# Graph-attention layer with adjacency mask, feed-forward block and layer norms

A Trainium2 kernel in raw Bass, and a series of changes to it. Each change is traced through the code, then its result is given.

The kernel runs in three stages. The first projects `x` to K, Q and V two token blocks at a time, splits K and Q into `high` and `low` parts that the sync engine stores to DRAM, and keeps V in `v_sb`. The second walks (tile, head) units through a software pipeline written by `every_step`: the tensor engine makes scores in two PSUM banks, the vector engine adds the mask and takes maxima, the scalar engine exponentiates, and transposed weights are multiplied by V, while GpSimd converts adjacency tiles to masks. The third stage applies the output projection, the feed-forward block and both layer norms block by block. Hand-placed semaphores order the engines within each stage, with thresholds that are constants, loop expressions, or registers advanced by `wait_then_add` or `reg_alu`.

## The inputs

The reference program's inputs, by name, type and shape:

~~~text
x: float32 [4096, 256]
adj: int32 [4096, 4096]
L0_gnn_Wq: float32 [256, 256]
L0_gnn_bq: float32 [256]
L0_gnn_Wk: float32 [256, 256]
L0_gnn_bk: float32 [256]
L0_gnn_Wv: float32 [256, 256]
L0_gnn_bv: float32 [256]
L0_gnn_Wo: float32 [256, 256]
L0_gnn_bo: float32 [256]
L0_gnn_W1: float32 [1024, 256]
L0_gnn_b1: float32 [1024]
L0_gnn_W2: float32 [256, 1024]
L0_gnn_b2: float32 [256]
L0_gnn_ln1_g: float32 [256]
L0_gnn_ln1_b: float32 [256]
L0_gnn_ln2_g: float32 [256]
L0_gnn_ln2_b: float32 [256]
~~~

## The kernel

This version passes the check below. Parts that the changes do not touch are left out, as marked.

~~~python
import concourse.bass as bass
from concourse import mybir
from contextlib import ExitStack
def build_gnn_layer(nc, x, adj, Wq, bq, Wk, bk, Wv, bv, Wo, bo, W1, b1, W2, b2,
                    ln1_g, ln1_b, ln2_g, ln2_b, out):
    fp32, fp32r, bf16, i32 = (mybir.dt.float32, mybir.dt.float32r, mybir.dt.bfloat16, mybir.dt.int32)
    ALU, ACT, AX = mybir.AluOpType, mybir.ActivationFunctionType, mybir.AxisListType
    ds = bass.ds
    N, D = x.shape
    FF = W1.shape[0]
    P = 128
    BANK = 512
    HEADS, DK = 8, 32
    GROUP = P // DK
    GROUPS = HEADS // GROUP
    HALVES = 4
    KB = D // P
    FB = FF // P
    TILES = N // P
    SUB = BANK // P
    BLOCKS = N // BANK
    SCALE = float(DK) ** -0.5
    MASKED = -1.0e9 / SCALE
    LOWEST = -3.0e38
    EPS = 1e-5
    k_halves = nc.dram_tensor("k_halves", (HALVES, D, N), fp32, kind="Internal").ap()
    q_halves = nc.dram_tensor("q_halves", (HALVES, D, N), fp32, kind="Internal").ap()
    ctx_dram = nc.dram_tensor("ctx_rows", (N, D), fp32, kind="Internal").ap()
    def expected(eng):
        register = eng.alloc_register()
        eng.reg_mov(register, 0)
        return register
    def wait_then_add(eng, semaphore, register, step):
        eng.wait_ge(semaphore, register)
        eng.reg_alu(register, register, step, ALU.add)
    def allocators(stack):
        def sb(name, shape, dt=fp32):
            return stack.enter_context(nc.sbuf_tensor(name, shape, dt))
        def bank(name):
            return stack.enter_context(nc.psum_tensor(name, [P, BANK], fp32))
        def sem(name):
            return stack.enter_context(nc.semaphore(name))
        return sb, bank, sem
    def token_block(a, b):
        return a[ds(b * BANK, BANK), :].rearrange("(s p) d -> p s d", p=P)
    whole = ExitStack()
    with whole:
# ... lines 48 to 50 left out
        with ExitStack() as stage:
# ... lines 52 to 76 left out
            low_ready = sem("low_ready")
            halves_stored = [sem(f"halves_stored{i}") for i in range(2)]
            v_done = sem("v_done")
            v_ready = sem("v_ready")
            PAIRS = BLOCKS // 2
            STORES = 4 * HALVES
            block = stage.enter_context(nc.Block())
            @block.gpsimd
            def _(pool):
                nc.gpsimd.memset(ident[:, :], 0.0).then_inc(ident_zeroed, 1)
                pool.wait_ge(ident_zeroed, 1)
                nc.gpsimd.affine_select(out=ident[:, :], in_=ident[:, :], compare_op=ALU.not_equal,
                                        fill=1.0, base=0, pattern=[[-1, P]],
                                        channel_multiplier=1).then_inc(ident_ready, 1)
            @block.sync
            def _(sp):
                for rows, w in zip(w_rows, (Wk, Wq, Wv)):
                    sp.dma_start(rows[:, :, :], w.rearrange("(f p) d -> p f d", p=P)).then_inc(w_in, 16)
                with nc.allow_non_contiguous_dma(reason="two columns of biases"):
                    sp.dma_start(bias_k[:, :], bk.rearrange("(f p) -> p f", p=P)).then_inc(bias_in, 16)
                    sp.dma_start(bias_q[:, :], bq.rearrange("(f p) -> p f", p=P)).then_inc(bias_in, 16)
                for s in range(2):
                    sp.dma_start(bias_v[:, s, :], bv.partition_broadcast(P)).then_inc(bias_in, 16)
                high_next, low_next = expected(sp), expected(sp)
                sp.reg_mov(high_next, 1)
                sp.reg_mov(low_next, 1)
                with sp.Fori(0, PAIRS) as i:
                    for par in range(2):
                        sp.wait_ge(x_turned, 4 * i)
                        sp.dma_start(x_rows[par][:, :, :], token_block(x, 2 * i + par)).then_inc(x_in[par], 16)
                    for par in range(2):
                        cols = ds((2 * i + par) * BANK, BANK)
                        for o in range(4):
                            dst = (k_halves, q_halves)[o // KB]
                            rows = slice((o % KB) * P, (o % KB + 1) * P)
                            high_at = ((0, 2), (0, 1))[o // KB]
                            low_at = ((1, 3), (2, 3))[o // KB]
                            if o == 0:
                                wait_then_add(sp, high_ready, high_next, 1)
                            else:
                                sp.wait_ge(high_ready, high_next)
                            for r in high_at:
                                sp.dma_start(dst[r, rows, cols], high[par][o][:, :].bitcast(fp32)).then_inc(halves_stored[par], 16)
                            if o > 0:
                                sp.reg_alu(high_next, high_next, 1, ALU.add)
                            sp.wait_ge(low_ready, low_next)
                            for r in low_at:
                                sp.dma_start(dst[r, rows, cols], low[par][o][:, :].bitcast(fp32)).then_inc(halves_stored[par], 16)
                            sp.reg_alu(low_next, low_next, 1, ALU.add)
                for par in range(2):
                    sp.wait_ge(halves_stored[par], PAIRS * STORES * 16)
            @block.tensor
            def _(pe):
                pe.wait_ge(ident_ready, 1)
                pe.wait_ge(w_in, 48)
                for w in range(3):
                    if w == 2:
                        pe.wait_ge(w_copied, 1)
                    for c in range(KB):
                        for f in range(KB):
                            last = nc.tensor.transpose(w_ps[w % 2][:, c * D + f * P:c * D + (f + 1) * P],
                                                       w_rows[w][:, f, c * P:(c + 1) * P], ident[:, :])
                    last.then_inc(w_turned, 1)
                pe.wait_ge(w_copied, 3)
                with pe.Fori(0, PAIRS) as i:
                    for par in range(2):
                        pe.wait_ge(x_in[par], 16 * i + 16)
                        pe.wait_ge(x_copied, 4 * i + 2 * par)
                        for c in range(KB):
                            for s in range(SUB):
                                last = nc.tensor.transpose(x_ps[c][:, s * P:(s + 1) * P],
                                                           x_rows[par][:, s, c * P:(c + 1) * P], ident[:, :])
                            last.then_inc(x_turned, 1)
                        pe.wait_ge(x_copied, 4 * i + 2 * par + 2)
                        for o in range(4):
                            w, f = o // KB, o % KB
                            n = 8 * i + 4 * par + o
                            pe.wait_ge(low_ready, 8 * i if par == 0 and o < 2 else n - 1)
                            for c in range(KB):
                                last = nc.tensor.matmul(qk_ps[o % 2][:, :], w_cols[w][:, c, f * P:(f + 1) * P],
                                                        x_cols[par][:, c, :], start=(c == 0), stop=(c == KB - 1))
                            last.then_inc(qk_done, 1)
                        for k in range(2):
                            pe.wait_ge(v_ready, 4 * i + 2 * par)
                            for s in range(2):
                                for c in range(KB):
                                    last = nc.tensor.matmul(
                                        v_ps[k][:, s * D:(s + 1) * D],
                                        x_cols[par][:, c, (2 * k + s) * P:(2 * k + s + 1) * P],
                                        w_cols[2][:, c, :], start=(c == 0), stop=(c == KB - 1))
                            last.then_inc(v_done, 1)
            @block.scalar
            def _(act):
                for w in range(3):
                    act.wait_ge(w_turned, w + 1)
                    nc.scalar.activation(w_cols[w][:, :, :].rearrange("p c n -> p (c n)"), w_ps[w % 2][:, :],
                                         ACT.Copy).then_inc(w_copied, 1)
                act.wait_ge(bias_in, 64)
                with act.Fori(0, PAIRS) as i:
                    for par in range(2):
                        act.wait_ge(v_done, 4 * i)
                        for c in range(KB):
                            act.wait_ge(x_turned, 4 * i + 2 * par + c + 1)
                            nc.scalar.activation(x_cols[par][:, c, :], x_ps[c][:, :], ACT.Copy).then_inc(x_copied, 1)
                        act.wait_ge(halves_stored[par], 16 * STORES * i)
                        for o in range(4):
                            bias = (bias_k, bias_q)[o // KB]
                            act.wait_ge(qk_done, 8 * i + 4 * par + o + 1)
                            nc.scalar.activation(high[par][o][:, :], qk_ps[o % 2][:, :], ACT.Identity,
                                                 bias=bias[:, o % KB:o % KB + 1]).then_inc(high_ready, 1)
            @block.vector
            def _(dve):
                dve.wait_ge(bias_in, 64)
                with dve.Fori(0, PAIRS) as i:
                    for par in range(2):
                        dve.wait_ge(halves_stored[par], 16 * STORES * i)
                        for o in range(4):
                            bias = (bias_k, bias_q)[o // KB]
                            dve.wait_ge(high_ready, 8 * i + 4 * par + o + 1)
                            nc.vector.scalar_tensor_tensor(
                                out=low[par][o][:, :], in0=qk_ps[o % 2][:, :], scalar=bias[:, o % KB:o % KB + 1],
                                in1=high[par][o][:, :].bitcast(fp32), op0=ALU.add,
                                op1=ALU.subtract).then_inc(low_ready, 1)
                        for k in range(2):
                            dve.wait_ge(v_done, 4 * i + 2 * par + k + 1)
                            nc.vector.tensor_tensor(
                                v_sb[:, ds((2 * i + par) * SUB + 2 * k, 2), :],
                                v_ps[k][:, :].rearrange("p (s n) -> p s n", s=2), bias_v[:, :, :],
                                ALU.add).then_inc(v_ready, 1)
        with ExitStack() as stage:
            sb, bank, sem = allocators(stage)
            CHUNKS = N // BANK
            CONV = 1024
            CONVS = N // CONV
            SCORES, TURNS = 2, 4
            UNITS = TILES * HEADS
            STEPS = 8
# ... lines 214 to 258 left out
            DVE_GROUPS = (0, 4)
            ACT_GROUPS = tuple(c for c in range(CHUNKS) if c not in DVE_GROUPS)
            def wait_copied(eng, unit, c):
                if c in DVE_GROUPS:
                    eng.wait_ge(dve_copied, len(DVE_GROUPS) * unit + DVE_GROUPS.index(c) + 1)
                else:
                    eng.wait_ge(act_copied, len(ACT_GROUPS) * unit + ACT_GROUPS.index(c) + 1)
            def every_step(eng, step, ahead_of_loop=None):
                for u in range(2):
                    step(u, u, u)
                half = UNITS // GROUPS
                for g in range(GROUPS):
                    first = 2 if g == 0 else g * half + 2
                    for u in range(first, first + STEPS - 2 if g == 0 else first + 6):
                        step(u, u % STEPS, u)
                    start = g * half + STEPS
                    if ahead_of_loop:
                        ahead_of_loop(start)
                    with eng.Fori(0, (half - STEPS) // STEPS) as i:
                        for j in range(STEPS):
                            step(start + STEPS * i + j, j, None)
                    if g < GROUPS - 1:
                        for u in range((g + 1) * half, (g + 1) * half + 2):
                            step(u, u % STEPS, u)
                for u in range(UNITS, UNITS + 4):
                    step(u, u % STEPS, u)
            def has(u, lag):
                return not isinstance(u, int) or 0 <= u - lag < UNITS
            def group_of(n, lag):
                return 0 if n - lag < UNITS // GROUPS else 1
            block = stage.enter_context(nc.Block())
            @block.sync
            def _(sp):
                def load_k(g):
                    for h in range(GROUP):
                        if g:
                            sp.wait_ge(scored, CHUNKS * (g * UNITS // GROUPS - GROUP + h + 1))
                        rows = ds((g * GROUP + h) * DK, DK)
                        for r in range(HALVES):
                            sp.dma_start(k_stack[h][r * DK:(r + 1) * DK, :].bitcast(fp32), k_halves[r, rows, :]).then_inc(k_in[h], 16)
                adj_used_next = expected(sp)
                def load_tile(g, tg, par, first):
                    t = g * TILES + tg
                    if not first:
                        sp.wait_ge(scored, CHUNKS * GROUP * (t - 1))
                    for r in range(HALVES):
                        src = q_halves[r, g * P:(g + 1) * P, ds(tg * P, P)].rearrange("(h d) n -> d h n", d=DK)
                        sp.dma_start(q_stack[par][r * DK:(r + 1) * DK, :, :].bitcast(fp32), src).then_inc(q_in[par], 16)
                    if not (first and par == 0):
                        sp.wait_ge(mask_ready, t)
                    sp.dma_start(adj_diag[:, :], adj[ds(tg * P, P), ds(tg * P, P)]).then_inc(diag_in, 16)
                    for c in range(CONVS):
                        if not isinstance(t, int):
                            wait_then_add(sp, adj_used, adj_used_next, 1)
                        elif t > 0 or c >= 2:
                            sp.wait_ge(adj_used, CONVS * t + c - 1)
                        sp.dma_start(adj_part[c % 2][:, :],
                                     adj[ds(tg * P, P), c * CONV:(c + 1) * CONV]).then_inc(adj_in[c % 2], 16)
                for g in range(GROUPS):
                    if g == 0:
                        load_k(0)
                    for par in range(2):
                        load_tile(g, par, par, g == 0)
                    if g:
                        load_k(g)
                    sp.reg_mov(adj_used_next, CONVS * (g * TILES + 2) - 1)
                    with sp.Fori(1, TILES // 2) as i:
                        for par in range(2):
                            load_tile(g, 2 * i + par, par, False)
            @block.gpsimd
            def _(pool):
                added_next, ready_next, masked_next = expected(pool), expected(pool), expected(pool)
                adj_in_next = [expected(pool) for _ in range(2)]
                def convert_tile(g, tg, par, first):
                    t = g * TILES + tg
                    looped = not isinstance(t, int)
                    pool.wait_ge(diag_in, 16 * t + 16)
                    pool.wait_ge(diag_step, 3 * t + 1)
                    nc.gpsimd.tensor_tensor(adj_diag[:, :], adj_diag[:, :], ident_i[:, :],
                                            ALU.add).then_inc(diag_step, 1)
                    if looped:
                        wait_then_add(pool, mask_ready, ready_next, 1)
                        wait_then_add(pool, diag_step, added_next, 3)
                    else:
                        pool.wait_ge(diag_step, 3 * t + 2)
                        if t > 0:
                            pool.wait_ge(mask_ready, t)
                    nc.gpsimd.tensor_scalar(mask_diag[:, :], adj_diag[:, :], 0.0, MASKED, ALU.is_equal,
                                            ALU.mult).then_inc(diag_step, 1)
                    for c in range(CONVS):
                        if looped:
                            wait_then_add(pool, adj_in[c % 2], adj_in_next[c % 2], 16)
                            wait_then_add(pool, masked, masked_next,
                                          CHUNKS // CONVS if c < CONVS - 1
                                          else CHUNKS * GROUP - (CONVS - 1) * CHUNKS // CONVS)
                        else:
                            pool.wait_ge(adj_in[c % 2], 16 * (CONVS // 2) * t + 16 * (c // 2) + 16)
                            if t >= 2:
                                pool.wait_ge(masked, last_use(t) + (c + 1) * CHUNKS // CONVS)
                        nc.gpsimd.tensor_scalar(mask[par][:, c * CONV:(c + 1) * CONV], adj_part[c % 2][:, :],
                                                0.0, MASKED, ALU.is_equal, ALU.mult).then_inc(adj_used, 1)
                    pool.wait_ge(adj_used, CONVS * t + CONVS)
                    pool.wait_ge(diag_step, 3 * t + 3)
                    nc.gpsimd.tensor_copy(mask[par][:, ds(tg * P, P)], mask_diag[:, :]).then_inc(diag_step, 1)
                    pool.wait_ge(diag_step, 3 * t + 4)
                    pool.sem_inc(mask_ready, 1)
                def last_use(t):
                    return CHUNKS * (GROUP * (t - 1) - 1)
                for g in range(GROUPS):
                    for par in range(2):
                        convert_tile(g, par, par, g == 0)
                    t = g * TILES + 2
                    pool.reg_mov(ready_next, t)
                    pool.reg_mov(added_next, 3 * t + 2)
                    pool.reg_mov(masked_next, last_use(t) + CHUNKS // CONVS)
                    for k in range(2):
                        pool.reg_mov(adj_in_next[k], 16 * (CONVS // 2) * t + 16)
                    with pool.Fori(1, TILES // 2) as i:
                        for par in range(2):
                            convert_tile(g, 2 * i + par, par, False)
            @block.tensor
            def _(pe):
                def step(u, m, n):
                    h = m % GROUP
                    par = m // GROUP
                    for c in range(CHUNKS):
                        if has(u, 0):
                            if c == 0 and h == 0:
                                pe.wait_ge(q_in[par], 8 * (u - m) + 16 * HALVES)
                            if c == 0 and n is not None and n % (UNITS // GROUPS) < GROUP:
                                pe.wait_ge(k_in[h], 16 * HALVES * (group_of(n, 0) + 1))
                            if n is None or n > 0 or c >= SCORES:
                                pe.wait_ge(masked, CHUNKS * u + c - SCORES + 1)
                            nc.tensor.matmul(score_ps[c % SCORES][:, :], q_stack[par][:, h, :],
                                             k_stack[h][:, c * BANK:(c + 1) * BANK],
                                             start=True, stop=True).then_inc(scored, 1)
                        if has(u, 2):
                            v = u - 2
                            if c % (CHUNKS // 2) == 0:
                                pe.wait_ge(exped, 2 * v + c // (CHUNKS // 2) + 1)
                            if c >= TURNS:
                                wait_copied(pe, v, c - TURNS)
                            elif n is None or n > 2:
                                wait_copied(pe, v - 1, c + CHUNKS - TURNS)
                            for j in range(SUB):
                                kt = c * SUB + j
                                last = nc.tensor.transpose(turn_ps[c % TURNS][:, j * P:(j + 1) * P],
                                                           exps[(m - 2) % 4][:, kt * P:(kt + 1) * P], ident[:, :])
                            last.then_inc(turned, 1)
                        lag, gr = (2, c - 2) if c >= 2 else (3, c + CHUNKS - 2)
                        if has(u, lag):
                            v = u - lag
                            wait_copied(pe, v, gr)
                            if gr == 0:
                                if n is None or n > 2:
                                    pe.wait_ge(ctx_copied, v)
                            head = (m - lag) % GROUP
                            for j in range(SUB):
                                kt = gr * SUB + j
                                last = nc.tensor.matmul(
                                    ctx_ps[j * DK:(j + 1) * DK, 0:P],
                                    v_heads(n, lag, kt, head),
                                    turned_sb[gr % 4][:, j * P:(j + 1) * P],
                                    start=(gr == 0), stop=(gr == CHUNKS - 1), tile_position=(0, j * DK))
                            last.then_inc(weighed, 1)
                        if c == 4 and has(u, 3):
                            v = u - 3
                            pe.wait_ge(ctx_copied, v + 1)
                            if n is None or n > 3:
                                pe.wait_ge(normed, v)
                            nc.tensor.matmul(fold_ps[:, 0:DK], ctx_cols[:, :], fold[:, :],
                                             start=True, stop=True).then_inc(folded, 1)
                loop_group = [0]
                def v_heads(n, lag, kt, head):
                    g = group_of(n, lag) if n is not None else loop_group[0]
                    f = (g * GROUP + head) * DK
                    return v_sb[:, kt, f:f + DK]
                def counted(u, m, n):
                    if n is not None:
                        loop_group[0] = group_of(n, 0)
                    step(u, m, n)
                pe.wait_ge(fold_made, GROUP)
                every_step(pe, counted)
            @block.scalar
            def _(act):
                def step(u, m, n):
                    for half in range(2):
                        if has(u, 1):
                            v, b = u - 1, (m - 1) % 4
                            if half == 0:
                                act.wait_ge(max_ready, v + 1)
                            cols = slice(half * N // 2, (half + 1) * N // 2)
                            nc.scalar.activation(exps[b][:, cols], exps[b][:, cols], ACT.Exp,
                                                 bias=neg_max[:, b:b + 1], scale=SCALE,
                                                 accum_out=half_sums[:, b, half:half + 1]).then_inc(exped, 1)
                        if has(u, 2):
                            v = u - 2
                            for c in ACT_GROUPS:
                                if c // (CHUNKS // 2) != half:
                                    continue
                                act.wait_ge(turned, CHUNKS * v + c + 1)
                                if n is None or n > 2 or c >= 4:
                                    act.wait_ge(weighed, CHUNKS * v + c - 3)
                                nc.scalar.activation(turned_sb[c % 4][:, :], turn_ps[c % TURNS][:, :],
                                                     ACT.Copy).then_inc(act_copied, 1)
                    if m % GROUP == 3 and (n is None or n >= 7):
                        act.wait_ge(normed, u - 3)
                        par = ((m - 7) % STEPS) // GROUP
                        store(u - 7, n, par)
                def store(v, n, par):
                    g = group_of(n, 7) if n is not None else loop_group[0]
                    row = (v - g * (UNITS // GROUPS)) * (P // GROUP)
                    act.dma_start(ctx_dram[ds(row, P), g * P:(g + 1) * P],
                                  ctx_rows[par][:, :]).then_inc(ctx_stored[par], 16)
                loop_group = [0]
                def counted(u, m, n):
                    if n is not None:
                        loop_group[0] = group_of(n, 0)
                    step(u, m, n)
                every_step(act, counted)
                for par in range(2):
                    act.wait_ge(ctx_stored[par], 16 * TILES * GROUPS // 2)
            @block.vector
            def _(dve):
                nc.vector.tensor_copy(ident_i[:, :], ident[:, :]).then_inc(diag_step, 1)
                for j in range(GROUP):
                    nc.vector.tensor_copy(fold[j * DK:(j + 1) * DK, :],
                                          ident[j * DK:(j + 1) * DK, j * DK:(j + 1) * DK]).then_inc(fold_made, 1)
                scored_next = expected(dve)
                def step(u, m, n):
                    h, par = m % GROUP, m // GROUP
                    for c in range(CHUNKS):
                        if has(u, 0):
                            if c == 0:
                                if h == 0:
                                    dve.wait_ge(mask_ready, tile_count(u - m, par))
                                if n is None or n >= 4:
                                    dve.wait_ge(turned, CHUNKS * (u - 3))
                            if n is None:
                                wait_then_add(dve, scored, scored_next, 1)
                            else:
                                dve.wait_ge(scored, CHUNKS * u + c + 1)
                            cols = slice(c * BANK, (c + 1) * BANK)
                            nc.vector.tensor_tensor_reduce(
                                out=exps[m % 4][:, cols], in0=score_ps[c % SCORES][:, :], in1=mask[par][:, cols],
                                scale=1.0, scalar=LOWEST, op0=ALU.add, op1=ALU.max,
                                accum_out=part_max[:, m % 2, c:c + 1]).then_inc(masked, 1)
                        if c in DVE_GROUPS and has(u, 2):
                            v = u - 2
                            dve.wait_ge(turned, CHUNKS * v + c + 1)
                            if n is None or n > 2 or c >= 4:
                                dve.wait_ge(weighed, CHUNKS * v + c - 3)
                            nc.vector.tensor_copy(turned_sb[c % 4][:, :], turn_ps[c % TURNS][:, :]).then_inc(dve_copied, 1)
                        if c == 1 and has(u, 2):
                            v, b = u - 2, (m - 2) % 4
                            dve.wait_ge(exped, 2 * v + 2)
                            nc.vector.tensor_tensor(row_sum[:, b:b + 1], half_sums[:, b, 0:1],
                                                    half_sums[:, b, 1:2], ALU.add).then_inc(sum_found, 1)
                        if c == 3 and has(u, 2):
                            v, b = u - 2, (m - 2) % 4
                            dve.wait_ge(sum_found, v + 1)
                            nc.vector.reciprocal(inv_sum[:, b:b + 1], row_sum[:, b:b + 1]).then_inc(inv_ready, 1)
                        if c == 2 and has(u, 3):
                            v = u - 3
                            dve.wait_ge(weighed, CHUNKS * (v + 1))
                            if n is None or n > 3:
                                dve.wait_ge(folded, v)
                            nc.vector.tensor_copy(ctx_cols[:, :], ctx_ps[:, 0:P]).then_inc(ctx_copied, 1)
                        if c == 6 and has(u, 3):
# ... lines 528 to 533 left out
                            nc.vector.tensor_scalar(ctx_rows[tile_par][:, b * DK:(b + 1) * DK], fold_ps[:, 0:DK],
                                                    inv_sum[:, b:b + 1], None, ALU.mult).then_inc(normed, 1)
                    if has(u, 0):
                        dve.wait_ge(masked, CHUNKS * u + CHUNKS)
                        nc.vector.reduce_max(row_max[:, m % 2:m % 2 + 1], part_max[:, m % 2, :],
                                             AX.X).then_inc(max_found, 1)
                        dve.wait_ge(max_found, u + 1)
                        nc.vector.tensor_scalar(neg_max[:, m % 4:m % 4 + 1], row_max[:, m % 2:m % 2 + 1], -SCALE,
                                                None, ALU.mult).then_inc(max_ready, 1)
                def tile_count(first, par):
                    if isinstance(first, int):
                        return first // GROUP + par + 1
                    return tiles_before[0] + par + 1
                tiles_before = [0]
                def counted(u, m, n):
                    if n is None:
                        tiles_before[0] = (u - m) // GROUP
                    step(u, m, n)
                every_step(dve, counted, lambda start: dve.reg_mov(scored_next, CHUNKS * start + 1))
        with ExitStack() as stage:
            sb, bank, sem = allocators(stage)
            wo_rows = sb("wo_rows", [P, KB, D])
            w1_rows = sb("w1_rows", [P, FB, D])
            w2_rows = sb("w2_rows", [P, KB, FF])
            wo_cols = sb("wo_cols", [P, KB, D])
# ... lines 559 to 567 left out
            h1_t = [sb(f"h1_t{i}", [P, KB, BANK]) for i in range(2)]
            hidden = sb("hidden", [P, FB, BANK])
            pre = [sb(f"pre{i}", [P, SUB, D]) for i in range(2)]
            stats = [sb(f"stats{i}", [P, SUB, 6]) for i in range(2)]
            mean_var = [sb(f"mean_var{i}", [P, SUB, 2]) for i in range(2)]
            var_eps = [sb(f"var_eps{i}", [P, SUB]) for i in range(2)]
            idle = sb("idle", [P, 1])
            std = [sb(f"std{i}", [P, SUB]) for i in range(2)]
            std_inv = [sb(f"std_inv{i}", [P, SUB]) for i in range(2)]
            newton = [sb(f"newton{i}", [P, SUB]) for i in range(2)]
            final = [sb(f"final{i}", [P, SUB, D]) for i in range(2)]
            turn_ps = [bank(f"c_turn_ps{i}") for i in range(2)]
            wo_ps = [bank(f"wo_ps{i}") for i in range(2)]
# ... lines 581 to 601 left out
            PAIRS = BLOCKS // 2
            block = stage.enter_context(nc.Block())
            @block.sync
            def _(sp):
                sp.dma_start(wo_rows[:, :, :], Wo.rearrange("(f p) d -> p f d", p=P)).then_inc(wts_in, 16)
                sp.dma_start(w1_rows[:, :, :], W1.rearrange("(f p) d -> p f d", p=P)).then_inc(wts_in, 16)
                sp.dma_start(w2_rows[:, :, :], W2.rearrange("(f p) d -> p f d", p=P)).then_inc(wts_in, 16)
                for k, a in row_names.items():
                    sp.dma_start(rows_of[k][:, :], a.partition_broadcast(P)).then_inc(rows_in, 16)
                with nc.allow_non_contiguous_dma(reason="eight columns of biases"):
                    sp.dma_start(b1_cols[:, :], b1.rearrange("(f p) -> p f", p=P)).then_inc(rows_in, 16)
                def load(b, par, first):
                    if not first:
                        sp.wait_ge(wo_read, 2 * b - 2)
                    sp.dma_start(ctx_in_sb[par][:, :, :], token_block(ctx_dram, b)).then_inc(ctx_in[par], 16)
                    sp.dma_start(x_in_sb[par][:, :, :], token_block(x, b)).then_inc(xr_in[par], 16)
                def store(b, par):
                    sp.wait_ge(final_ready, b + 1)
                    sp.dma_start(token_block(out, b), final[par][:, :, :]).then_inc(out_stored[par], 16)
                for par in range(2):
                    load(par, par, True)
                with sp.Fori(0, PAIRS - 1) as i:
                    for par in range(2):
                        load(2 * i + 2 + par, par, False)
                        store(2 * i + par, par)
                for par in range(2):
                    store(BLOCKS - 2 + par, par)
                for par in range(2):
                    sp.wait_ge(out_stored[par], 16 * PAIRS)
            NORM = 2 + 16
            def ln1_before(b):
                return NORM * (2 * b - 1)
            def ln2_before(b, last_block):
                return NORM * (2 * b + (1 if last_block else 2))
            def blockwise(eng, step):
                for par in range(2):
                    step(par, par, par == 0, False)
                with eng.Fori(1, PAIRS - 1) as i:
                    for par in range(2):
                        step(2 * i + par, par, False, False)
                for par in range(2):
                    step(BLOCKS - 2 + par, par, False, par == 1)
            @block.tensor
            def _(pe):
                pe.wait_ge(wts_in, 48)
                n = 0
                for rows, cols, nf in ((wo_rows, wo_cols, KB), (w1_rows, w1_cols, FB)):
                    for f0 in range(0, nf, 2):
# ... lines 650 to 665 left out
                pe.wait_ge(wt_copied, n)
                def project(b, par, first):
                    pe.wait_ge(ctx_in[par], 8 * (b - par) + 16)
                    for c in range(KB):
# ... lines 670 to 685 left out
                def turn_h1(b, par):
                    pe.wait_ge(h1_ready, b + 1)
                    for c in range(KB):
# ... lines 689 to 691 left out
                        last.then_inc(c_turned, 1)
                def up(b, par, first):
                    pe.wait_ge(c_copied, 4 * b + 4)
                    for m in range(FB):
# ... lines 696 to 700 left out
                        last.then_inc(up_done, 1)
                def down(b, first):
                    pe.wait_ge(up_read, FB * b + FB)
                    for k in range(2):
# ... lines 705 to 714 left out
                def step(b, par, first, last):
                    if not last:
                        project(b + 1, 1 - par, False)
                    up(b, par, first)
                    down(b, first)
                    if not last:
                        turn_h1(b + 1, 1 - par)
                blockwise(pe, step)
            @block.scalar
            def _(act):
                n = 0
                for cols, nf in ((wo_cols, KB), (w1_cols, FB)):
                    for f0 in range(0, nf, 2):
                        act.wait_ge(wt_turned, n + 1)
                        nc.scalar.activation(cols[:, :, f0 * P:(f0 + 2) * P],
                                             turn_ps[n % 2][:, :].rearrange("p (c n) -> p c n", c=KB),
                                             ACT.Copy).then_inc(wt_copied, 1)
                        n += 1
                for m0 in range(0, FB, 2):
                    act.wait_ge(wt_turned, n + 1)
                    nc.scalar.activation(w2_cols[:, m0:m0 + 2, :],
                                         turn_ps[n % 2][:, :].rearrange("p (m n) -> p m n", m=2),
                                         ACT.Copy).then_inc(wt_copied, 1)
                    n += 1
                act.wait_ge(rows_in, 16 * (len(row_names) + 1))
                def ctx_copy(b, first):
                    for c in range(KB):
                        act.wait_ge(c_turned, 4 * b + c + 1)
                        if not first:
                            act.wait_ge(wo_done, 2 * b)
                        nc.scalar.activation(ctx_t[:, c, :], turn_ps[c][:, :], ACT.Copy).then_inc(c_copied, 1)
                def h1_copy(b, par, early):
                    for c in range(KB):
                        act.wait_ge(c_turned, 4 * b + c + 3)
                        if not early:
                            act.wait_ge(up_done, FB * (b - 1))
                        nc.scalar.activation(h1_t[par][:, c, :], turn_ps[c][:, :], ACT.Copy).then_inc(c_copied, 1)
                def root(w, before):
                    act.wait_ge(ln_step, before + 11)
                    nc.scalar.activation(std[w][:, :], var_eps[w][:, :], ACT.Sqrt).then_inc(std_ready, 1)
                ctx_copy(0, True)
                root(0, 0)
                h1_copy(0, 0, True)
                def step(b, par, first, last):
                    if not last:
                        ctx_copy(b + 1, False)
                    for m in range(FB):
                        if m == 2 and not first:
                            root(1, ln2_before(b - 1, False))
                        act.wait_ge(up_done, FB * b + m + 1)
                        if not first:
                            act.wait_ge(down_done, 2 * b)
                        nc.scalar.activation(hidden[:, m, :], up_ps[m % 2][:, :], ACT.Relu,
                                             bias=b1_cols[:, m:m + 1]).then_inc(up_read, 1)
                    if not last:
                        root(0, ln1_before(b + 1))
                        h1_copy(b + 1, 1 - par, first)
                blockwise(act, step)
                root(1, ln2_before(BLOCKS - 1, True))
            @block.vector
            def _(dve):
                def norm(w, done, which, gain, shift, to, end):
                    for s in range(SUB):
                        nc.vector.bn_stats(stats[w][:, s, :], pre[w][:, s, :]).then_inc(ln_step, 1)
                    dve.wait_ge(ln_step, done + 4)
                    nc.vector.memset(idle[:, :], 0.0)
                    for s in range(SUB):
                        nc.vector.bn_aggr(mean_var[w][:, s, :], stats[w][:, s, :]).then_inc(ln_step, 1)
                    dve.wait_ge(ln_step, done + 8)
                    nc.vector.tensor_scalar(var_eps[w][:, :], mean_var[w][:, :, 1], EPS, None,
                                            ALU.add).then_inc(ln_step, 1)
                    dve.wait_ge(std_ready, which + 1)
                    nc.vector.reciprocal(std_inv[w][:, :], std[w][:, :]).then_inc(ln_step, 1)
# ... lines 788 to 794 left out
                    nc.vector.tensor_scalar(newton[w][:, :], newton[w][:, :], -0.5, 1.5, ALU.mult,
                                            ALU.add).then_inc(ln_step, 1)
                    dve.wait_ge(ln_step, done + 13)
                    nc.vector.tensor_tensor(std_inv[w][:, :], std_inv[w][:, :], newton[w][:, :],
# ... lines 799 to 848 left out
                def step(b, par, first, last):
                    if not first:
                        ln2(b - 1, 1 - par, isinstance(b, int) and b < 3, False)
                    if not last:
                        ln1(b + 1, 1 - par, False)
                blockwise(dve, step)
                ln2(BLOCKS - 1, 1, False, True)
_INS = ["x", "adj", "L0_gnn_Wq", "L0_gnn_bq", "L0_gnn_Wk", "L0_gnn_bk", "L0_gnn_Wv", "L0_gnn_bv", "L0_gnn_Wo",
        "L0_gnn_bo", "L0_gnn_W1", "L0_gnn_b1", "L0_gnn_W2", "L0_gnn_b2", "L0_gnn_ln1_g", "L0_gnn_ln1_b",
        "L0_gnn_ln2_g", "L0_gnn_ln2_b"]
def kernel(**inputs):
# ... lines 860 to 865 left out
    for name in _INS:
        a = _np.ascontiguousarray(inputs[name])
        arrays[f"in_{name}"] = a
        args.append(nc.dram_tensor(f"in_{name}", a.shape, _mybir.dt.from_np(a.dtype), kind="ExternalInput").ap())
    out = nc.dram_tensor("out_h2", inputs["x"].shape, _mybir.dt.float32, kind="ExternalOutput").ap()
# ... lines 871 to 874 left out
~~~

## The check

Each version is built for the chip and then run in the instruction-level simulator with its race detector on. The run must end, and the outputs must be finite and agree with the reference within bounds. A version can fail by a data race (a PSUM bank conflict among them), a semaphore race, a deadlock, NaN or inf, wrong values, a read of memory that it has not written, or a refusal by the build. The simulator fills memory that was never written with NaN and refuses most reads of bytes that still belong to an earlier tile.

## Change 1, to the kernel above

~~~diff
--- before.py
+++ after.py
@@ -549,7 +549,7 @@
                     if n is None:
                         tiles_before[0] = (u - m) // GROUP
                     step(u, m, n)
-                every_step(dve, counted, lambda start: dve.reg_mov(scored_next, CHUNKS * start + 1))
+                every_step(dve, counted)
         with ExitStack() as stage:
             sb, bank, sem = allocators(stage)
             wo_rows = sb("wo_rows", [P, KB, D])
@@ -571,7 +571,6 @@
             stats = [sb(f"stats{i}", [P, SUB, 6]) for i in range(2)]
             mean_var = [sb(f"mean_var{i}", [P, SUB, 2]) for i in range(2)]
             var_eps = [sb(f"var_eps{i}", [P, SUB]) for i in range(2)]
-            idle = sb("idle", [P, 1])
             std = [sb(f"std{i}", [P, SUB]) for i in range(2)]
             std_inv = [sb(f"std_inv{i}", [P, SUB]) for i in range(2)]
             newton = [sb(f"newton{i}", [P, SUB]) for i in range(2)]
@@ -777,7 +776,6 @@
                     for s in range(SUB):
                         nc.vector.bn_stats(stats[w][:, s, :], pre[w][:, s, :]).then_inc(ln_step, 1)
                     dve.wait_ge(ln_step, done + 4)
-                    nc.vector.memset(idle[:, :], 0.0)
                     for s in range(SUB):
                         nc.vector.bn_aggr(mean_var[w][:, s, :], stats[w][:, s, :]).then_inc(ln_step, 1)
                     dve.wait_ge(ln_step, done + 8)
~~~

The change drops the callback that sets `scored_next` ahead of each attention loop on the vector engine, and removes the `idle` buffer with its memset in `norm`. Two things are to be checked: whether `scored_next` equals `CHUNKS * start + 1` on entry to each `Fori`, and whether every `bn_aggr` reads `stats` only after the `bn_stats` writes it needs have completed.

`expected` leaves `scored_next` at 0, and without the callback only `wait_then_add(dve, scored, scored_next, 1)` changes it, which runs when `n is None`. For `g == 0` units 0 to 7 are peeled with an integer `n`, so the first `Fori` starts at unit 8 with the register at 0 where `8 * CHUNKS + 1` is needed. In that loop chunk `c` of unit `u` waits for `CHUNKS * (u - 8) + c`, eight units and one matmul short.

At unit 8, chunk 0, the wait asks for 0. The vector engine has seen score matmuls only through unit 7, and `turned` at `CHUNKS * (u - 3)` covers transposes issued up to step 6. Nothing orders its read of `score_ps[0]` after the matmul writing that bank. The Trainium skill's PSUM page says the hardware does not arbitrate two engines on one bank and quadrant.

In `norm`, `SUB` is 4: four `bn_stats` each add 1 and `dve.wait_ge(ln_step, done + 4)` still stands before `bn_aggr`. The removed memset adds to no semaphore, so no wait depended on it; the race on the score bank decides.

Verdict: it fails with a data race.

Result: the version failed with a data race.

~~~text
PsumBankConflict: PSUM bank conflict (core 0): DVE READ(score_ps0) and the earlier PE WRITE(score_ps0) both use PSUM bank 0, partitions 0-31, and nothing orders them: the earlier instruction is PE instruction #650 and engine DVE is only synchronized with PE instructions through #641. Two engines may not access one 2048-byte PSUM bank within the same 32-partition quadrant at the same time, reads included and whether or not their bytes overlap (here partitions 0-127 on PE and 0-127 on DVE): the bank is one single-ported RAM per partition and the hardware does not arbitrate. On trn2 the NEFF runs to completion and NRT reports TRAINIUM_NC_ERROR_TYPE_PSUM_COLLISION (NRT_EXEC_COMPLETED_WITH_ERR, code 1004), a colliding read can return corrupted data and a colliding Activation or DVE write is mostly dropped; measured for every pairing of a PE write, an Activation read or write and a DVE read or write in one block, clean across quadrants and across banks. Order the two with a semaphore wait, or put them on different banks. (neuron-cc's scheduler fences such pairs, in a pass concourse does not run; Tile serializes the accesses to each PSUM bank.)
[cut]
~~~

## Change 2, to the kernel above

~~~diff
--- before.py
+++ after.py
@@ -494,10 +494,7 @@
                                     dve.wait_ge(mask_ready, tile_count(u - m, par))
                                 if n is None or n >= 4:
                                     dve.wait_ge(turned, CHUNKS * (u - 3))
-                            if n is None:
-                                wait_then_add(dve, scored, scored_next, 1)
-                            else:
-                                dve.wait_ge(scored, CHUNKS * u + c + 1)
+                            dve.wait_ge(scored, CHUNKS * u + c + 1)
                             cols = slice(c * BANK, (c + 1) * BANK)
                             nc.vector.tensor_tensor_reduce(
                                 out=exps[m % 4][:, cols], in0=score_ps[c % SCORES][:, :], in1=mask[par][:, cols],
@@ -549,7 +546,7 @@
                     if n is None:
                         tiles_before[0] = (u - m) // GROUP
                     step(u, m, n)
-                every_step(dve, counted, lambda start: dve.reg_mov(scored_next, CHUNKS * start + 1))
+                every_step(dve, counted)
         with ExitStack() as stage:
             sb, bank, sem = allocators(stage)
             wo_rows = sb("wo_rows", [P, KB, D])
~~~

The change replaces the vector engine's register-held wait on `scored` inside the attention loops by the computed value `CHUNKS * u + c + 1`, and drops the callback that set `scored_next`. Two things are to be checked: whether that value, with `u` a loop expression, counts exactly the matmul that fills `score_ps[c % SCORES]`, and whether no remaining wait depends on `scored_next` or `ahead_of_loop`.

Each score matmul carries `.then_inc(scored, 1)`, and `every_step` takes the units in rising order on both engines: 0 to 7, the first loop, the next group's eight peeled units, the second loop. Each unit makes `CHUNKS` score matmuls, so the one for unit `u`, chunk `c`, is number `CHUNKS * u + c + 1`. Inside a loop `u` is `start + STEPS * i + j`, the true unit, so the new wait names exactly that matmul. The Trainium skill's TensorE page states that matmuls complete in program order, so the count cannot arrive from a later one. Refilling a bank is held by `pe.wait_ge(masked, CHUNKS * u + c - SCORES + 1)`, which uses the same kind of loop expression and covers the reduction two chunks earlier in the same bank.

`scored_next` is still allocated by `expected(dve)`, but its only reading line was the removed `wait_then_add`. `ahead_of_loop` defaults to `None` and is guarded by `if ahead_of_loop:`; the tensor and scalar programs already call `every_step` without it. No remaining wait uses either, so every read of `score_ps` stays ordered.

Verdict: it passes the check.

Result: the version passed the check.

## Change 3, to the kernel above

~~~diff
--- before.py
+++ after.py
@@ -111,18 +111,12 @@
                             rows = slice((o % KB) * P, (o % KB + 1) * P)
                             high_at = ((0, 2), (0, 1))[o // KB]
                             low_at = ((1, 3), (2, 3))[o // KB]
-                            if o == 0:
-                                wait_then_add(sp, high_ready, high_next, 1)
-                            else:
-                                sp.wait_ge(high_ready, high_next)
+                            wait_then_add(sp, high_ready, high_next, 1)
                             for r in high_at:
                                 sp.dma_start(dst[r, rows, cols], high[par][o][:, :].bitcast(fp32)).then_inc(halves_stored[par], 16)
-                            if o > 0:
-                                sp.reg_alu(high_next, high_next, 1, ALU.add)
-                            sp.wait_ge(low_ready, low_next)
+                            wait_then_add(sp, low_ready, low_next, 1)
                             for r in low_at:
                                 sp.dma_start(dst[r, rows, cols], low[par][o][:, :].bitcast(fp32)).then_inc(halves_stored[par], 16)
-                            sp.reg_alu(low_next, low_next, 1, ALU.add)
                 for par in range(2):
                     sp.wait_ge(halves_stored[par], PAIRS * STORES * 16)
             @block.tensor
~~~

The change makes the sync engine wait on `high_ready` and `low_ready` through `wait_then_add` for every `o`, so each register advances before the stores are issued. Two things are to be checked: whether each wait compares against the count of the `high[par][o]` or `low[par][o]` about to be stored, and whether `high_next` and `low_next` advance exactly once per `o` throughout the `Fori`.

The scalar engine adds 1 to `high_ready` for each `high[par][o]`, and the vector engine adds 1 to `low_ready` for each `low[par][o]`, both in order of `par` and `o`. With 8 per pair, the tile of pair `i` is number `8 * i + 4 * par + o + 1`. Both registers still start at 1 from the kept `reg_mov` lines. `wait_then_add` compares with the register first and only then adds 1, so the first wait asks for 1, the next for 2, and each asks for the tile about to be stored. The stores follow the wait in the sync program and do not use the register, so advancing it before them changes nothing they depend on.

Each register has one `wait_then_add` per `o` and no other advance, since the `reg_alu` lines are removed together with the plain waits. That gives 8 additions per trip, and trip `i` begins at `8 * i + 1`. The stores per `par` remain 16, equal to `STORES`, so the reuse waits and the final `PAIRS * STORES * 16` still match. Every store reads a finished tile.

Verdict: it passes the check.

Result: the version passed the check.
